# Setup phase of the attention kernel: placing of the clock-warming matmuls, the value-sum and router-sum products, and the bias assembly on VectorE

A Trainium2 kernel in raw Bass, reviewed for correctness before it was run.

## The reference

~~~python
import numpy as np
import jax
import jax.numpy as jnp
def _softmax(x, axis=-1):
    return jax.nn.softmax(x, axis=axis)
def _gelu(x):
    return jax.nn.gelu(x, approximate=True)
def _silu(x):
    return jax.nn.silu(x)
def _sigmoid(x):
    return jax.nn.sigmoid(x)
def _layernorm(x, axis=-1, eps=1e-05):
    m = jnp.mean(x, axis=axis, keepdims=True)
    v = jnp.var(x, axis=axis, keepdims=True)
    return (x - m) / jnp.sqrt(v + eps)
def _scatter_add(tgt, idx, src, axis=0):
    return tgt.at[idx].add(src)
def _segment_sum(src, seg, n):
    return jax.ops.segment_sum(src, seg, n)
kernel_name = 'mk_seq_postln_d1_jaxref_r8_70a1f8'
def setup_inputs(seed: int=0):
    np.random.seed(seed)
    _w = jnp.asarray
    def _L0_attn_setup():
        import jax, jax.numpy as jnp
        import numpy as np
        LN_EPS = 1e-05
        key = jax.random.key(seed)
        ks = jax.random.split(key, 5)
        B, S, E, H = (4, 128, 128, 16)
        sd = E ** (-0.5)
        return {'x': jax.random.normal(ks[0], (B, S, E), jnp.float32), 'Wq': jax.random.normal(ks[1], (E, E), jnp.float32) * sd, 'Wk': jax.random.normal(ks[2], (E, E), jnp.float32) * sd, 'Wv': jax.random.normal(ks[3], (E, E), jnp.float32) * sd, 'bias_table': jax.random.normal(ks[4], (2 * S - 1, H), jnp.float32) * 0.02, 'ln_gamma': jnp.ones((E,), jnp.float32), 'ln_beta': jnp.zeros((E,), jnp.float32)}
    _L0_attn_in = _L0_attn_setup()
    def _L0_ffn_setup():
        import jax, jax.numpy as jnp
        import numpy as np
        B, T, D, FF, E, TOP_K = (8, 256, 128, 512, 8, 2)
        key = jax.random.key(seed)
        kx, kr, k1, k2 = jax.random.split(key, 4)
        x = jax.random.normal(kx, (B, T, D), dtype=jnp.float32)
        Wr = jax.random.normal(kr, (E, D), dtype=jnp.float32) * 0.02
        W1 = jax.random.normal(k1, (E, D, FF), dtype=jnp.float32) * 0.02
        W2 = jax.random.normal(k2, (E, FF, D), dtype=jnp.float32) * 0.02
        return {'x': x, 'Wr': Wr, 'W1': W1, 'W2': W2}
    _L0_ffn_in = _L0_ffn_setup()
    _d = {'L0_attn_x': _L0_attn_in['x'], 'L0_attn_Wq': _L0_attn_in['Wq'], 'L0_attn_Wk': _L0_attn_in['Wk'], 'L0_attn_Wv': _L0_attn_in['Wv'], 'L0_attn_bias_table': _L0_attn_in['bias_table'], 'L0_attn_ln_gamma': _L0_attn_in['ln_gamma'], 'L0_attn_ln_beta': _L0_attn_in['ln_beta'], 'L0_ffn_Wr': _L0_ffn_in['Wr'], 'L0_ffn_W1': _L0_ffn_in['W1'], 'L0_ffn_W2': _L0_ffn_in['W2']}
    _x0 = _d['L0_attn_x']
    _d['L0_attn_x'] = jax.random.normal(jax.random.fold_in(jax.random.key(seed), 1), (2, 1024, 128), dtype=_x0.dtype)
    del _x0
    return _d
def reference(L0_attn_x, L0_attn_Wq, L0_attn_Wk, L0_attn_Wv, L0_attn_bias_table, L0_attn_ln_gamma, L0_attn_ln_beta, L0_ffn_Wr, L0_ffn_W1, L0_ffn_W2):
    def _L0_attn_ref(x, Wq, Wk, Wv, bias_table, ln_gamma, ln_beta):
        import jax, jax.numpy as jnp
        import numpy as np
        LN_EPS = 1e-05
        B, S, E = x.shape
        H = bias_table.shape[1]
        d = E // H
        scale = E ** (-0.5)
        q = (x @ Wq.T).reshape(B, S, H, d).transpose(0, 2, 1, 3)
        k = (x @ Wk.T).reshape(B, S, H, d).transpose(0, 2, 1, 3)
        v = (x @ Wv.T).reshape(B, S, H, d).transpose(0, 2, 1, 3)
        attn = jax.nn.softmax(jnp.einsum('bhsd,bhtd->bhst', q, k) * scale, axis=-1)
        rel_idx = jnp.arange(S)[:, None] - jnp.arange(S)[None, :] + (S - 1)
        rel_bias = bias_table[rel_idx].transpose(2, 0, 1)
        attn = attn + rel_bias[None]
        out = jnp.einsum('bhst,bhtd->bhsd', attn, v)
        out = out.transpose(0, 2, 1, 3).reshape(B, S, E)
        mu = out.mean(-1, keepdims=True)
        var = out.var(-1, keepdims=True)
        out = (out - mu) * jax.lax.rsqrt(var + LN_EPS) * ln_gamma + ln_beta
        return out
    def _L0_ffn_ref(x, Wr, W1, W2):
        import jax, jax.numpy as jnp
        import numpy as np
        B, T, D, FF, E, TOP_K = (8, 256, 128, 512, 8, 2)
        Bs, Ts, Ds = x.shape
        Ne = Wr.shape[0]
        xf = x.reshape(-1, Ds)
        N = xf.shape[0]
        logits = xf @ Wr.T
        topk_vals, topk_idx = jax.lax.top_k(logits, TOP_K)
        w = jax.nn.softmax(topk_vals.astype(jnp.float32), axis=-1).astype(x.dtype)
        idx_flat = topk_idx.reshape(-1)
        w_flat = w.reshape(-1)
        sort_idx = jnp.argsort(idx_flat)
        rev = sort_idx // TOP_K
        sw = w_flat[sort_idx]
        perm = xf[rev]
        S = perm.shape[0]
        chunks = perm.reshape(Ne, S // Ne, Ds)
        h = jax.nn.gelu(jnp.einsum('ecd,edf->ecf', chunks, W1), approximate=False)
        eo = jnp.einsum('ecf,efd->ecd', h, W2).reshape(S, Ds)
        out = jnp.zeros((N, Ds), dtype=x.dtype).at[rev].add(eo * sw[:, None])
        return out.reshape(Bs, Ts, Ds)
    x = L0_attn_x
    x = _layernorm(x + _L0_attn_ref(x, L0_attn_Wq, L0_attn_Wk, L0_attn_Wv, L0_attn_bias_table, L0_attn_ln_gamma, L0_attn_ln_beta), axis=-1)
    x = _layernorm(x + _L0_ffn_ref(x, L0_ffn_Wr, L0_ffn_W1, L0_ffn_W2), axis=-1)
    return x
_drawn_inputs = setup_inputs
def setup_inputs(seed=0):
    import zlib
    import numpy as np
    out = dict(_drawn_inputs(seed))
    spreads = {'L0_attn_ln_gamma': (1.0, 0.2), 'L0_attn_ln_beta': (0.0, 0.1)}
    factors = {}
    for name, (base, spread) in spreads.items():
        noise = np.random.default_rng([zlib.crc32(name.encode()), seed]).standard_normal(out[name].shape)
        drawn = base * np.exp(spread * noise) if base else spread * noise
        out[name] = jnp.asarray(drawn.astype(out[name].dtype))
    for name, factor in factors.items():
        out[name] = (out[name] * factor).astype(out[name].dtype)
    return out
~~~

## The kernel before

This version passed the check below.

Parts that the change does not touch are left out, as marked.

~~~python
from contextlib import ExitStack
import numpy as np
import concourse.bass as bass
from concourse import mybir
F32 = mybir.dt.float32
BF16 = mybir.dt.bfloat16
I32 = mybir.dt.int32
U32 = mybir.dt.uint32
ALU = mybir.AluOpType
ACT = mybir.ActivationFunctionType
AX_X = mybir.AxisListType.X
P = 128
B, S, E = 2, 1024, 128
H = 16
D = E // H
N = B * S
NT = N // P
TABLE = 255
SCALE = float(E) ** -0.5
LN_EPS = 1e-5
NE, FF = 8, 512
CHUNK = 2 * N // NE
FC = FF // P
Q_PARTS = [0, 0, 0, 1, 1, 2]
K_PARTS = [0, 1, 2, 0, 1, 0]
ROWS = D * len(Q_PARTS)
MROWS = 3
HROWS = 64
KROWS = ROWS + MROWS
PAIRS = H // 2
HALF = 512
GH = 4
NG = H // GH
KC = S // P
UNITS = B * (S // HALF) * NG
GROUP = 3
TILES = [(c, hh) for c in range(KC) for hh in range(GH)]
GROUPS = [TILES[i:i + GROUP] for i in range(0, len(TILES), GROUP)]
GPU = len(GROUPS)
RING = 4
ITER_UNITS = NG
ITERS = UNITS // ITER_UNITS
GPI = GPU * ITER_UNITS
ST = HALF // P
VW = 32
ROWF = E + 1
UNIT_DMAS = 5
ROUTE_UNIT = 1
ZROWS = 4
V_ITER = 15
CONST_STEPS = 22
SAFE = 36.0
def build(nc, x_rows, x_t, w_qkv_t, bias_toeplitz, bias_last, gamma, beta, wr_t, w1, w2, out):
    ctx = ExitStack()
    with ctx:
        def sb(name, shape, dt=F32):
            return ctx.enter_context(nc.sbuf_tensor(name, shape, dt))
        def psum(name, shape, dt=F32):
            return ctx.enter_context(nc.psum_tensor(name, shape, dt))
        def sem(name):
            return ctx.enter_context(nc.semaphore(name))
        q_op = nc.dram_tensor("q_op", (B, PAIRS, 2, KROWS, S), BF16, kind="Internal").ap()
        k_op = nc.dram_tensor("k_op", (B, PAIRS, 2, KROWS, S), BF16, kind="Internal").ap()
        by_rank = nc.dram_tensor("by_rank", (NE * N, ROWF), F32, kind="Internal").ap()
        by_slot = nc.dram_tensor("by_slot", (2 * N, E), F32, kind="Internal").ap()
# ... lines 66 to 69 left out
        is_safe = sb("is_safe", [1, 1], I32)
        row_max = sb("row_max", [P, GH * KC])
        neg_max = sb("neg_max", [GH * KC, 2, P])
        max_part = sb("max_part", [GH * KC, MROWS, P], BF16)
        xt_sb = sb("xt_sb", [P, N])
        wqkv_sb = sb("wqkv_sb", [P, 3 * E])
        part = [sb(f"part{j}", [P, 2, N], BF16) for j in range(3)]
        resid = sb("resid", [P, 2, HALF])
        v_aug = sb("v_aug", [P, B * KC, H * VW])
        toep = sb("toep", [P, H, 2 * P])
        last_bc = sb("last_bc", [P, E])
        gamma_bc = sb("gamma_bc", [P, E])
        beta_bc = sb("beta_bc", [P, E])
        xb = sb("xb", [P, NT, E])
        wr_sb = sb("wr_sb", [P, NE])
        wr_c = sb("wr_c", [P, NE])
        ident = sb("ident", [P, P])
        ones = sb("ones", [P, P])
        tri = sb("tri", [P, P], BF16)
        ones_bf = sb("ones_bf", [P, P], BF16)
        pad_rows = sb("pad_rows", [B * PAIRS * 2, 2, HALF], BF16)
        zero_fill = sb("zero_fill", [P, ZROWS * ROWF])
        vsum = sb("vsum", [P, B, 3, E])
        ubase = sb("ubase", [P, B, 3, E])
        corr_t = sb("corr_t", [P, B * NG, 2 * P])
        bias_out = sb("bias_out", [P, NT, E])
        q_g = [sb(f"q_g{i}", [P, 2, HALF], BF16) for i in range(2)]
        k_g = [sb(f"k_g{i}", [P, 2, S], BF16) for i in range(2)]
        v_g = [sb(f"v_g{i}", [P, KC, GH * VW]) for i in range(2)]
        probs = sb("probs", [P, RING, GROUP, HALF])
        out_t = [sb(f"out_t{i}", [P, HALF]) for i in range(2)]
# ... lines 101 to 159 left out
        part1_ready = sem("part1_ready")
        resid_ready = sem("resid_ready")
        part2_ready = sem("part2_ready")
        part3_ready = sem("part3_ready")
# ... lines 164 to 177 left out
        v_copied = sem("v_copied")
        vsum_ready = sem("vsum_ready")
        base_ready = sem("base_ready")
        corr_ready = sem("corr_ready")
        corr_copied = sem("corr_copied")
# ... lines 183 to 232 left out
        SETUP_SLOTS = [scores[i // 3][:, i % 3, :] for i in range(6)] + [bank[0][:], bank[1][:]]
# ... lines 234 to 246 left out
        def _(sp):
# ... lines 248 to 251 left out
            sp.dma_start(toep[:], bias_toeplitz).then_inc(aux_loaded[0], 16)
            sp.dma_start(last_bc[:], bias_last.broadcast_to([P, E])).then_inc(aux_loaded[4], 16)
            for j, ready in enumerate((part1_ready, part2_ready, part3_ready)):
                sp.wait_ge(ready, 4)
# ... lines 256 to 261 left out
            with sp.Fori(0, B) as b:
                sp.wait_ge(batch_stored, b + 1)
                settle(sp)
                with sp.Fori(0, S // HALF) as half:
                    for g in range(NG):
                        i = g % 2
                        sp.wait_ge(unit_done, sp.snap(b * (NG * S // HALF) + half * NG + g + 1))
                        qs = bass.ds(half * HALF, HALF)
                        for a in range(2):
# ... lines 271 to 273 left out
                            sp.dma_start(q_g[i][rows, :, :], q_op[bass.ds(b, 1), 2 * g:2 * g + 2, a, :, qs]
                                         .rearrange("o p r s -> r (o p) s")).then_inc(operands_loaded[i], 16)
                        sp.dma_start(v_g[i][:], v_aug[:, bass.ds(b * KC, KC), g * GH * VW:(g + 1) * GH * VW]
                                     ).then_inc(operands_loaded[i], 16)
            with sp.Fori(0, NE // 2) as c2:
# ... lines 279 to 299 left out
        def _(pool):
# ... lines 301 to 307 left out
            for i, op in enumerate((q_op, k_op)):
                pool.dma_start(op.rearrange("b p a r s -> (b p a) r s")[:, ROWS:KROWS, :]
                               .rearrange("x r (h s) -> x (r h) s", s=HALF),
                               pad_rows[:, i:i + 1, :].broadcast_to([B * PAIRS * 2, MROWS * S // HALF, HALF])
                               ).then_inc(pads_stored, 16)
            step(nc.gpsimd.memset(ones[:], 1.0))
            step(nc.gpsimd.memset(ident[:], 0.0))
            step(nc.gpsimd.memset(ones_bf[:], 1.0))
# ... lines 316 to 324 left out
            va = v_aug[:].rearrange("p c (h w) -> p c h w", w=VW)
            step(nc.gpsimd.memset(va[:, 0:KC, :, D:VW], 0.0))
            step(nc.gpsimd.memset(va[:, KC:, :, D:VW], 0.0))
            pool.wait_ge(const_step, 14)
            step(nc.gpsimd.memset(va[:, :, :, D:D + 1], 1.0))
            step(nc.gpsimd.memset(expo[:], -0.5))
            step(nc.gpsimd.iota(iota8[:], pattern=[[0, ST], [1, NE]], base=0, channel_multiplier=0,
                                allow_small_or_imprecise_dtypes=True))
            step(nc.gpsimd.iota(ids[:], pattern=[[1, 2], [2 * P, NT]], base=0, channel_multiplier=2))
            step(nc.gpsimd.iota(slot_j[:], pattern=[[P, 4 * NE]], base=0, channel_multiplier=1,
                                allow_small_or_imprecise_dtypes=True))
            step(nc.gpsimd.memset(carry[:], 0.0))
            step(nc.gpsimd.memset(carry_bf[:], 0.0))
# ... lines 338 to 346 left out
            pool.dma_start(xb[:], x_rows.rearrange("(t p) d -> p t d", p=P)).then_inc(aux_loaded[1], 16)
            pool.dma_start(gamma_bc[:], gamma.broadcast_to([P, E])).then_inc(aux_loaded[2], 16)
            pool.dma_start(beta_bc[:], beta.broadcast_to([P, E])).then_inc(aux_loaded[3], 16)
            pool.wait_ge(aux_loaded[1], 16)
            pool.wait_ge(aux_loaded[3], 16)
            nc.gpsimd.tensor_tensor(xb[:], xb[:], beta_bc[:].unsqueeze(1).broadcast_to([P, NT, E]), ALU.add
                                    ).then_inc(xb_ready, 1)
            fill = by_rank.rearrange("(p f r) d -> p f (r d)", p=P, r=ZROWS)
            n_fill = fill.shape[1]
            for i in range(2):
                pool.wait_ge(operands_loaded[i], 2 * UNIT_DMAS * 16)
                pool.dma_start(fill[:, i * n_fill // 2:(i + 1) * n_fill // 2, :],
                               zero_fill[:].unsqueeze(1).broadcast_to([P, n_fill // 2, ZROWS * ROWF])
                               ).then_inc(rank_zeroed, 16)
            pool.sem_inc(pay_free, 1)
# ... lines 362 to 370 left out
            G_ITER = 5
# ... lines 372 to 403 left out
            def scatter(i, c):
                for t in range(4):
                    pool.indirect_dma_start(out=by_slot, in_=y_g[i][:, t, :], in_offset=None,
                                            out_offset=bass.IndirectOffsetOnAxis(ap=sidx[i][:, t:t + 1], axis=0)
                                            ).then_inc(slots_sent[i], 16)
            def work_off(i, c, base, turned=True, ahead=True):
                if turned:
                    pool.wait_ge(xg_turned, c + 2)
# ... lines 412 to 451 left out
        def _(act):
            act.dma_start(wr_sb[:], wr_t).then_inc(aux_loaded[5], 16)
            for i in range(9):
                if i < 8:
                    act.wait_ge(proj_ready, i + 1)
                    nc.scalar.copy(piece(0, i), SETUP_SLOTS[i]).then_inc(part1_ready, 1)
                if i > 0:
                    act.wait_ge(resid_ready, i)
                    nc.scalar.copy(piece(1, i - 1), resid[:, (i - 1) % 2, :]).then_inc(part2_ready, 1)
            for i in range(4):
                act.wait_ge(v_ready, i + 1)
                nc.scalar.copy(v_aug[:, 4 * i:4 * i + 4, :].rearrange("p c (h w) -> p c h w", w=VW)[:, :, :, 0:D],
                               SETUP_SLOTS[i].rearrange("p (c h d) -> p c h d", c=4, d=D)).then_inc(v_copied, 1)
            for n in range(B * NG):
                act.wait_ge(corr_ready, n + 1)
                nc.scalar.copy(corr_t[:, n, :], bank[n % 2][:, 0:2 * P]).then_inc(corr_copied, 1)
            act.wait_ge(safe_known, 1)
            with act.If(act.value_load(is_safe[:]) == 0):
# ... lines 470 to 472 left out
                with act.Fori(0, B) as b:
                    for g in range(NG):
                        for a in range(2):
                            rows = slice(a * HROWS, a * HROWS + KROWS)
                            for op, to in ((k_op, max_k), (q_op, max_q)):
                                act.dma_start(to[rows, :, :],
                                              op[bass.ds(b, 1), 2 * g:2 * g + 2, a].rearrange("o p r s -> r (o p) s")
                                              ).then_inc(max_loaded, 16)
                        act.wait_ge(max_split, act.snap(b * NG + g + 1))
                        for j in range(MROWS):
                            act.dma_start(q_op[bass.ds(b, 1), 2 * g:2 * g + 2, :, ROWS + j, :]
                                          .rearrange("o p a (t s) -> (o p a) t s", s=P),
                                          max_part[:, j, :]).then_inc(max_stored, 16)
                        act.wait_ge(max_stored, act.snap(b * (NG * MROWS * 16) + (g + 1) * MROWS * 16))
                    settle(act)
                for i in range(2):
                    for a in range(2):
                        act.dma_start(q_g[i][a * HROWS:a * HROWS + KROWS, :, :],
                                      q_op[0, 2 * i:2 * i + 2, a, :, 0:HALF].rearrange("p r s -> r p s")
                                      ).then_inc(max_loaded, 16)
                act.wait_ge(max_loaded, B * NG * 64 + 64)
            act.sem_inc(maxima_known, 1)
            with act.Fori(0, ITERS) as it:
                for n in range(GPI):
                    size = len(GROUPS[n % GPU])
                    act.wait_ge(scores_ready, act.snap(it * GPI + n + 1))
                    nc.scalar.activation(probs[:, n % RING, 0:size, :], scores[n % 2][:, 0:size, :], ACT.Exp,
                                         scale=SCALE).then_inc(probs_ready, 1)
            act.wait_ge(gap_ready, 1)
            nc.scalar.activation(e_gap[:], gap[:], ACT.Exp).then_inc(e_ready, 1)
            act.wait_ge(const_step, CONST_STEPS)
            nc.scalar.activation(act_spare[:], ones[:, 0:1], ACT.Gelu)
            with act.Fori(0, NE // 2) as c2:
                for i in range(2):
                    for f in range(FC):
                        act.wait_ge(hidden_ready, act.snap(c2 * (2 * FC) + i * FC + f + 1))
                        nc.scalar.activation(h_t[i][:, f, :], SETUP_SLOTS[f], ACT.Gelu).then_inc(gelu_done, 1)
            act.wait_ge(weights_ready, 1)
            for q in range(4):
                act.wait_ge(slots_loaded[q], 16)
                for t in range(ST * q, ST * (q + 1)):
                    ins = nc.scalar.activation(slots[:, t, 0:E], slots[:, t, 0:E], ACT.Identity,
                                               scale=w_pair[:, 0, t:t + 1])
                ins.then_inc(slot0_weighted, 1)
            for q in range(4):
                act.wait_ge(shift_ready, q + 1)
                for t in range(ST * q, ST * (q + 1) if q < 3 else NT - ST // 2):
                    ins = nc.scalar.activation(x1_all[:, t, :], x1_all[:, t, :], ACT.Identity,
                                               bias=shift[:, t:t + 1], scale=rstd[:, t:t + 1])
                ins.then_inc(out_ready, 1)
        @block.tensor
        def _(pe):
            pe.sem_inc(unit_done, 2)
            pe.sem_inc(chunk_done, 2)
            pe.wait_ge(wx_loaded[4], 16)
            def keep_clock_up(n):
                for _ in range(n):
                    nc.tensor.matmul(bank[1][:], ones_bf[:], part[0][:, 0, 0:HALF], start=True, stop=True)
            for i in range(8):
                b, t, th = i // 4, i % 2, i // 2 % 2
                if t == 0:
                    pe.wait_ge(wx_loaded[2 * b + th], 16)
                tok = b * S + th * HALF
                nc.tensor.matmul(SETUP_SLOTS[i], wqkv_sb[:, t * E:(t + 1) * E], xt_sb[:, tok:tok + HALF],
                                 start=True, stop=True).then_inc(proj_ready, 1)
            for i in range(4):
                pe.wait_ge(resid_ready, i + 1)
                for c in range(4):
                    tok = (4 * i + c) * P
                    last = nc.tensor.matmul(SETUP_SLOTS[i][:, c * E:(c + 1) * E], xt_sb[:, tok:tok + P],
                                            wqkv_sb[:, 2 * E:3 * E], start=True, stop=True)
                last.then_inc(v_ready, 1)
            pe.wait_ge(const_step, CONST_STEPS)
            pe.wait_ge(aux_loaded[0], 16)
            pe.wait_ge(aux_loaded[5], 16)
            for b in range(B):
                for g in range(NG):
                    n = b * NG + g
                    if n == 0:
                        pe.wait_ge(resid_ready, 8)
                    if g == 0:
                        pe.wait_ge(v_copied, 2 * (b + 1))
                    if n == NG:
                        pe.wait_ge(bound_ready, 1)
                        nc.tensor.matmul(SETUP_SLOTS[4][0:1, 0:P], bound[:], ident[:], start=True, stop=True
                                         ).then_inc(bound_turned, 1)
                    if n >= 2:
                        pe.wait_ge(corr_copied, n - 1)
                    if n == NG + 2:
                        for bb in range(B):
                            pe.wait_ge(vsum_ready, bb + 1)
                            last = nc.tensor.matmul(SETUP_SLOTS[2 + 3 * bb][:, 0:3 * E], ones[:],
                                                    vsum[:, bb].rearrange("p k e -> p (k e)"), start=True, stop=True)
                        last = nc.tensor.matmul(SETUP_SLOTS[5][:, 3 * E:3 * E + NE], ones[:], wr_sb[:],
                                                start=True, stop=True)
                        last.then_inc(base_ready, 1)
                    for kc, cols in ((KC - 1, slice(0, 2 * P)), (KC - 2, slice(P, 2 * P))):
                        for hh in range(GH):
                            h = GH * g + hh
                            last = nc.tensor.matmul(bank[n % 2][32 * hh:32 * hh + VW, 0:cols.stop - cols.start],
                                                    v_aug[:, b * KC + kc, h * VW:(h + 1) * VW], toep[:, h, cols],
                                                    start=(kc == KC - 1), stop=(kc == KC - 2))
                    last.then_inc(corr_ready, 1)
            for b in range(B):
                pe.wait_ge(corr_copied, NG * (b + 1))
                if b == 1:
                    pe.wait_ge(safe_known, 1)
                for g in range(NG):
                    for st in range(2):
                        last = nc.tensor.transpose(scores[b][:, st, g * P:(g + 1) * P],
                                                   corr_t[:, b * NG + g, st * P:(st + 1) * P], ident[:])
                last.then_inc(corr_turned, 1)
            keep_clock_up(14)
            pe.wait_ge(bias_ready, 2)
            pe.wait_ge(wr_centred, 1)
            def score_group(n, i, k, u):
                if k == 0:
                    pe.wait_ge(operands_loaded[i], u)
                for j, (c, hh) in enumerate(GROUPS[k]):
                    pair, a = hh // 2, hh % 2
                    rows = slice(a * HROWS, (a + 1) * HROWS)
                    last = nc.tensor.matmul(scores[n % 2][:, j, :], k_g[i][rows, pair, c * P:(c + 1) * P],
                                            q_g[i][rows, pair, :], start=True, stop=True)
                last.then_inc(scores_ready, 1)
            def value_group(n, i, k):
                for j, (c, hh) in enumerate(GROUPS[k]):
                    last = nc.tensor.matmul(bank[i][32 * hh:32 * hh + VW, :], v_g[i][:, c, hh * VW:(hh + 1) * VW],
                                            probs[:, n % RING, j, :], start=(c == 0), stop=(c == KC - 1))
                if k == GPU - 1:
                    last.then_inc(unit_done, 1)
            def turn_outputs(u, it, wait):
                i = u % 2
                pe.wait_ge(out_copied, wait)
                for st in range(ST):
                    last = nc.tensor.transpose(bank[i][:, st * P:(st + 1) * P], out_t[i][:, st * P:(st + 1) * P],
                                               ident[:])
                last.then_inc(out_turned, 1)
            def turn_y(it, units_read):
                pe.wait_ge(y_ln_ready, it + 1)
                pe.wait_ge(out_read, units_read + 1)
                for t in range(ST):
                    last = nc.tensor.transpose(bank[0][:, t * P:(t + 1) * P], y_ln[:, t, :], ident[:])
                last.then_inc(y_ln_turned, 1)
            def route_logits(it):
                pe.wait_ge(y_ln_t_copied, it + 1)
                for t in range(ST):
                    last = nc.tensor.matmul(bank[0][:, t * NE:(t + 1) * NE], y_ln_t[:, t * P:(t + 1) * P], wr_c[:],
                                            start=True, stop=True)
                last.then_inc(logits_ready, 1)
            def route_ranks(it):
                pe.wait_ge(mask_ready, it + 1)
                for t in range(ST):
                    o = bank[0][:, t * NE:(t + 1) * NE]
                    nc.tensor.matmul(o, ones_bf[:], carry_bf[:], start=True, stop=False)
                    for s in range(t):
                        nc.tensor.matmul(o, ones_bf[:], mask[:, s, :], start=False, stop=False)
                    last = nc.tensor.matmul(o, tri[:], mask[:, t, :], start=False, stop=True)
                last.then_inc(ranks_ready, 1)
            def unit(u, it, hooks=(), ahead=True):
                i = u % 2
                hooks = dict(hooks)
                for k in range(GPU):
                    n = u * GPU + k
# ... lines 636 to 651 left out
            with pe.If(pe.value_load(is_safe[:]) == 0):
                with pe.Fori(0, B * NG) as n:
                    pe.wait_ge(max_loaded, pe.snap(n * 64 + 64))
                    for j in range(GH * KC):
                        pair, a, st = j // KC // 2, j // KC % 2, j % KC
                        rows = slice(a * HROWS, a * HROWS + ROWS)
                        pe.wait_ge(max_taken, pe.snap(n * (GH * KC) + j + 1))
                        for c in range(2):
                            last = nc.tensor.matmul(scores[j % 2][:, c, :], max_q[rows, pair, st * P:(st + 1) * P],
                                                    max_k[rows, pair, c * HALF:(c + 1) * HALF], start=True, stop=True)
                        last.then_inc(max_scores, 1)
                    pe.wait_ge(max_taken, pe.snap(n * (GH * KC) + GH * KC + 2))
                    nc.tensor.transpose(bank[0][0:GH * KC, 0:P], row_max[:], ident[:]).then_inc(max_turned, 1)
            pe.wait_ge(operands_loaded[0], UNIT_DMAS * 16)
            pe.wait_ge(maxima_known, 1)
            for k in range(2):
                for_k = GROUPS[k]
                for j, (c, hh) in enumerate(for_k):
                    pair, a = hh // 2, hh % 2
                    rows = slice(a * HROWS, (a + 1) * HROWS)
                    last = nc.tensor.matmul(scores[k][:, j, :], k_g[0][rows, pair, c * P:(c + 1) * P],
                                            q_g[0][rows, pair, :], start=True, stop=True)
                last.then_inc(scores_ready, 1)
            unit(0, 0)
# ... lines 676 to 690 left out
            pe.wait_ge(rows_ready, ITERS)
            nc.tensor.matmul(bank[0][:, 0:NE], ones_bf[:], carry_bf[:], start=True, stop=True).then_inc(counts_ready, 1)
            def turn_rows(i, c, n):
                pe.wait_ge(gathered[i], n)
                for t in range(4):
                    last = nc.tensor.transpose(bank[i][:, t * P:(t + 1) * P], xg[i][:, t, 0:E], ident[:])
                last.then_inc(xg_turned, 1)
            def first_product(i, c, n):
                pe.wait_ge(w_loaded[i], n)
                pe.wait_ge(xg_copied, c + 1)
                for f in range(FC):
                    nc.tensor.matmul(SETUP_SLOTS[f], w1_g[i][:, f * P:(f + 1) * P], xg_t[i], start=True, stop=True
                                     ).then_inc(hidden_ready, 1)
            def second_product(i, c, n):
                pe.wait_ge(gelu_done, n)
                for f in range(FC):
                    last = nc.tensor.matmul(SETUP_SLOTS[4], w2_g[i][:, f, :], h_t[i][:, f, :],
                                            start=(f == 0), stop=(f == FC - 1))
                last.then_inc(chunk_done, 1)
            def turn_out(c):
                pe.wait_ge(y_copied, c + 1)
                for t in range(4):
                    last = nc.tensor.transpose(SETUP_SLOTS[5][:, t * P:(t + 1) * P], y_t[:, t * P:(t + 1) * P], ident[:])
                last.then_inc(y_turned, 1)
            def chunk(i, c, last=False):
# ... lines 716 to 723 left out
            pe.wait_ge(slots_known, 1)
            pe.wait_ge(rows_sent, UNITS // NG * 2 * ST * 16)
            keep_clock_up(16)
            turn_rows(0, 0, 64)
            first_product(0, 0, 32)
            with pe.Fori(0, NE // 2 - 1) as c2:
                for i in range(2):
                    chunk(i, pe.snap(c2 * 2 + i))
            chunk(0, NE - 2)
            chunk(1, NE - 1, last=True)
        @block.vector
        def _(dve):
            dve.sem_inc(out_read, 1)
            dve.sem_inc(ranks_read, 1)
            steps = [0]
            def own(ins, base=0):
                steps[0] += 1
                ins.then_inc(v_step, 1)
                dve.wait_ge(v_step, base + steps[0])
            for i in range(9):
                if i < 8:
                    dve.wait_ge(part1_ready, i + 1)
                    if i >= 2:
                        dve.wait_ge(part3_ready, i - 1)
                    nc.vector.tensor_tensor(resid[:, i % 2, :], SETUP_SLOTS[i], piece(0, i), ALU.subtract
                                            ).then_inc(resid_ready, 1)
                if i > 0:
                    dve.wait_ge(part2_ready, i)
                    nc.vector.tensor_tensor(piece(2, i - 1), resid[:, (i - 1) % 2, :], piece(1, i - 1), ALU.subtract
                                            ).then_inc(part3_ready, 1)
            for t in range(2):
                ins = nc.vector.tensor_reduce(qk_max[:, t:t + 1], part[0][:, t, :], AX_X, ALU.max,
                                              apply_absolute_value=True)
            own(ins)
            nc.vector.tensor_tensor(bound[:], qk_max[:, 0:1], qk_max[:, 1:2], ALU.mult).then_inc(bound_ready, 1)
            dve.wait_ge(const_step, CONST_STEPS)
            for b in range(B):
                dve.wait_ge(v_copied, 2 * (b + 1))
                va = v_aug[:, b * KC:(b + 1) * KC, :].rearrange("p c (h w) -> p h w c", w=VW)
                vs = [vsum[:, b, k].rearrange("p (h d) -> p h d", d=D) for k in range(3)]
                own(nc.vector.tensor_reduce(vs[0], va[:, :, 0:D, 0:KC - 2], AX_X, ALU.add))
                own(nc.vector.tensor_tensor(vs[1], vs[0], va[:, :, 0:D, KC - 2], ALU.add))
                nc.vector.tensor_tensor(vs[2], vs[1], va[:, :, 0:D, KC - 1], ALU.add).then_inc(vsum_ready, 1)
            dve.wait_ge(bound_turned, 1)
            own(nc.vector.tensor_reduce(head_bound[:], SETUP_SLOTS[4][0:1, 0:P].rearrange("p (h d) -> p h d", d=D),
                                        AX_X, ALU.add))
            own(nc.vector.tensor_reduce(bound_max[:], head_bound[:], AX_X, ALU.max))
            nc.vector.tensor_scalar(is_safe[:], bound_max[:], SAFE / (SCALE * 1.01), None, ALU.is_le
                                    ).then_inc(safe_known, 1)
            dve.wait_ge(base_ready, 1)
            dve.wait_ge(aux_loaded[4], 16)
            nc.vector.scalar_tensor_tensor(out=wr_c[:], in0=SETUP_SLOTS[5][:, 3 * E:3 * E + NE], scalar=-1.0 / E,
                                           in1=wr_sb[:], op0=ALU.mult, op1=ALU.add).then_inc(wr_centred, 1)
            for b in range(B):
                own(nc.vector.tensor_tensor(ubase[:, b], SETUP_SLOTS[2 + 3 * b][:, 0:3 * E].rearrange("p (k e) -> p k e", k=3),
                                            last_bc[:].unsqueeze(1).broadcast_to([P, 3, E]), ALU.mult))
            for b in range(B):
                ins = nc.vector.tensor_copy(bias_out[:, b * KC + 2:(b + 1) * KC, :],
                                            ubase[:, b, 2:3, :].broadcast_to([P, KC - 2, E]))
            own(ins)
            for b in range(B):
                dve.wait_ge(corr_turned, b + 1)
                nc.vector.tensor_tensor(
                    bias_out[:, b * KC:b * KC + 2, :].rearrange("p t (h d) -> p t h d", d=D),
                    scores[b][:, 0:2, :].rearrange("p t (h w) -> p t h w", w=VW)[:, :, :, 0:D],
                    ubase[:, b, 0:2, :].rearrange("p t (h d) -> p t h d", d=D), ALU.add).then_inc(bias_ready, 1)
            dve.sem_inc(max_taken, 2)
            dve.wait_ge(safe_known, 1)
            with dve.If(dve.value_load(is_safe[:]) == 0):
                with dve.Fori(0, B * NG) as n:
                    for j in range(GH * KC):
                        dve.wait_ge(max_scores, dve.snap(n * (GH * KC) + j + 1))
                        nc.vector.tensor_reduce(row_max[:, j:j + 1], scores[j % 2][:, 0:2, :].rearrange("p c s -> p (c s)"),
                                                AX_X, ALU.max).then_inc(max_taken, 1)
                    dve.wait_ge(max_turned, dve.snap(n + 1))
                    nc.vector.tensor_scalar(neg_max[:, 0, :], bank[0][0:GH * KC, 0:P], -1.0, None, ALU.mult
                                            ).then_inc(max_step, 1)
                    dve.wait_ge(max_step, dve.snap(n * 4 + 1))
                    nc.vector.tensor_copy(max_part[:, 0, :], neg_max[:, 0, :]).then_inc(max_step, 1)
                    dve.wait_ge(max_step, dve.snap(n * 4 + 2))
                    nc.vector.tensor_tensor(neg_max[:, 1, :], neg_max[:, 0, :], max_part[:, 0, :], ALU.subtract
                                            ).then_inc(max_step, 1)
                    dve.wait_ge(max_step, dve.snap(n * 4 + 3))
                    nc.vector.tensor_copy(max_part[:, 1, :], neg_max[:, 1, :]).then_inc(max_step, 1)
                    dve.wait_ge(max_step, dve.snap(n * 4 + 4))
                    nc.vector.tensor_tensor(max_part[:, 2, :], neg_max[:, 1, :], max_part[:, 1, :], ALU.subtract
                                            ).then_inc(max_split, 1)
            def read_unit(u, it):
                i = u % 2
                dve.wait_ge(unit_done, it * ITER_UNITS + u + 3)
                nc.vector.tensor_copy(out_t[i][:], bank[i][:]).then_inc(out_copied, 1)
                dve.wait_ge(out_turned, it * ITER_UNITS + u + 1)
                turned = bank[i][:].rearrange("p (t h w) -> p t h w", t=ST, w=VW)
                own(nc.vector.reciprocal(rden[:], turned[:, :, :, D]), base[0])
                nc.vector.tensor_tensor(
                    attn[:, :, u * GH * D:(u + 1) * GH * D].rearrange("p t (h d) -> p t h d", d=D),
                    turned[:, :, :, 0:D], rden[:].unsqueeze(3).broadcast_to([P, ST, GH, D]), ALU.mult
                ).then_inc(out_read, 1)
            base = [0]
            def statistics(src, n, at=0):
                for t in range(n):
                    ins = nc.vector.bn_stats(stats[:, at + t, :], src(t))
                own(ins, base[0])
                settle(dve)
                for t in range(n):
                    ins = nc.vector.bn_aggr(mv[:, at + t, :], stats[:, at + t, :])
                ins.then_inc(var_ready, 1)
            def normalise(out_ap, src, n, at=0):
                for t in range(n):
                    ins = nc.vector.tensor_scalar(out_ap(t), src(t), mv[:, at + t, 0:1], rstd[:, at + t:at + t + 1],
                                                  ALU.subtract, ALU.mult)
                return ins
            def first_norm(it):
                dve.wait_ge(out_read, it * ITER_UNITS + ITER_UNITS + 1)
                own(nc.vector.tensor_tensor(attn[:], attn[:], bias_out[:, bass.ds(it * ST, ST), :], ALU.add), base[0])
                statistics(lambda t: attn[:, t, :], ST)
                dve.wait_ge(var_ready, it * 2 + 1)
# ... lines 841 to 859 left out
            def route(it):
# ... lines 861 to 870 left out
                nc.vector.tensor_tensor(vals[:, :, bass.ds(it * ST, ST)], top8[:, :, 0:2].rearrange("p t k -> p k t"),
                                        rstd[:, 0:ST].unsqueeze(1).broadcast_to([P, 2, ST]), ALU.mult)
                own(nc.vector.tensor_copy(idx_f[:], idx8[:, :, 0:2].rearrange("p t k -> p k t")), base[0])
                for k in range(2):
                    ins = nc.vector.tensor_tensor(onehot[:, k], iota8[:],
                                                  idx_f[:, k].unsqueeze(2).broadcast_to([P, ST, NE]), ALU.is_equal)
                own(ins, base[0])
                nc.vector.tensor_tensor(mask[:], onehot[:, 0], onehot[:, 1], ALU.add).then_inc(mask_ready, 1)
# ... lines 879 to 932 left out
            def copy_y(i, c, first=False):
                dve.wait_ge(chunk_done, c + 3)
                nc.vector.tensor_copy(y_t, SETUP_SLOTS[4]).then_inc(y_copied, 1)
                dve.wait_ge(y_turned, c + 1)
                if not first:
                    dve.wait_ge(slots_sent[i], c * 32 - 32 * i)
                nc.vector.tensor_copy(y_g[i], SETUP_SLOTS[5].rearrange("p (t d) -> p t d", d=E)).then_inc(y_ready, 1)
            copy_rows(0, 0)
            for c in range(2):
                copy_rows(1 - c, c + 1)
                copy_y(c, c, first=True)
            with dve.Fori(1, NE // 2 - 1) as c2:
                for i in range(2):
# ... lines 946 to 968 left out
_SHAPES = [("out_0_dram", (N, E))]
def kernel(**inputs):
# ... lines 971 to 989 left out
    args = [nc.dram_tensor(n, a.shape, mybir.dt.from_np(a.dtype), kind="ExternalInput").ap() for n, a in arrays.items()]
    out = nc.dram_tensor("out_y", (N, E), F32, kind="ExternalOutput").ap()
# ... lines 992 to 995 left out
~~~

## The change

The setup phase is rearranged so that TensorE spends less time waiting before the main loop. A short burst of four dummy matmuls now runs before the Toeplitz correction products, where TensorE would otherwise wait for `toep`, and the burst of 14 before the main loop is dropped. The value-sum and router-sum products move out of the correction loop to just after it. VectorE makes the additions that raise `bias_ready` before it fills the remaining tiles of `bias_out`, so TensorE is released earlier.

~~~diff
--- before.py
+++ after.py
@@ -542,8 +542,10 @@
                     last = nc.tensor.matmul(SETUP_SLOTS[i][:, c * E:(c + 1) * E], xt_sb[:, tok:tok + P],
                                             wqkv_sb[:, 2 * E:3 * E], start=True, stop=True)
                 last.then_inc(v_ready, 1)
             pe.wait_ge(const_step, CONST_STEPS)
+            pe.wait_ge(resid_ready, 8)
+            keep_clock_up(4)
             pe.wait_ge(aux_loaded[0], 16)
             pe.wait_ge(aux_loaded[5], 16)
             for b in range(B):
                 for g in range(NG):
@@ -557,23 +559,22 @@
                         nc.tensor.matmul(SETUP_SLOTS[4][0:1, 0:P], bound[:], ident[:], start=True, stop=True
                                          ).then_inc(bound_turned, 1)
                     if n >= 2:
                         pe.wait_ge(corr_copied, n - 1)
-                    if n == NG + 2:
-                        for bb in range(B):
-                            pe.wait_ge(vsum_ready, bb + 1)
-                            last = nc.tensor.matmul(SETUP_SLOTS[2 + 3 * bb][:, 0:3 * E], ones[:],
-                                                    vsum[:, bb].rearrange("p k e -> p (k e)"), start=True, stop=True)
-                        last = nc.tensor.matmul(SETUP_SLOTS[5][:, 3 * E:3 * E + NE], ones[:], wr_sb[:],
-                                                start=True, stop=True)
-                        last.then_inc(base_ready, 1)
                     for kc, cols in ((KC - 1, slice(0, 2 * P)), (KC - 2, slice(P, 2 * P))):
                         for hh in range(GH):
                             h = GH * g + hh
                             last = nc.tensor.matmul(bank[n % 2][32 * hh:32 * hh + VW, 0:cols.stop - cols.start],
                                                     v_aug[:, b * KC + kc, h * VW:(h + 1) * VW], toep[:, h, cols],
                                                     start=(kc == KC - 1), stop=(kc == KC - 2))
                     last.then_inc(corr_ready, 1)
+            for bb in range(B):
+                pe.wait_ge(vsum_ready, bb + 1)
+                last = nc.tensor.matmul(SETUP_SLOTS[2 + 3 * bb][:, 0:3 * E], ones[:],
+                                        vsum[:, bb].rearrange("p k e -> p (k e)"), start=True, stop=True)
+            last = nc.tensor.matmul(SETUP_SLOTS[5][:, 3 * E:3 * E + NE], ones[:], wr_sb[:],
+                                    start=True, stop=True)
+            last.then_inc(base_ready, 1)
             for b in range(B):
                 pe.wait_ge(corr_copied, NG * (b + 1))
                 if b == 1:
                     pe.wait_ge(safe_known, 1)
@@ -581,9 +582,8 @@
                     for st in range(2):
                         last = nc.tensor.transpose(scores[b][:, st, g * P:(g + 1) * P],
                                                    corr_t[:, b * NG + g, st * P:(st + 1) * P], ident[:])
                 last.then_inc(corr_turned, 1)
-            keep_clock_up(14)
             pe.wait_ge(bias_ready, 2)
             pe.wait_ge(wr_centred, 1)
             def score_group(n, i, k, u):
                 if k == 0:
@@ -777,17 +777,17 @@
             for b in range(B):
                 own(nc.vector.tensor_tensor(ubase[:, b], SETUP_SLOTS[2 + 3 * b][:, 0:3 * E].rearrange("p (k e) -> p k e", k=3),
                                             last_bc[:].unsqueeze(1).broadcast_to([P, 3, E]), ALU.mult))
             for b in range(B):
-                ins = nc.vector.tensor_copy(bias_out[:, b * KC + 2:(b + 1) * KC, :],
-                                            ubase[:, b, 2:3, :].broadcast_to([P, KC - 2, E]))
-            own(ins)
-            for b in range(B):
                 dve.wait_ge(corr_turned, b + 1)
                 nc.vector.tensor_tensor(
                     bias_out[:, b * KC:b * KC + 2, :].rearrange("p t (h d) -> p t h d", d=D),
                     scores[b][:, 0:2, :].rearrange("p t (h w) -> p t h w", w=VW)[:, :, :, 0:D],
                     ubase[:, b, 0:2, :].rearrange("p t (h d) -> p t h d", d=D), ALU.add).then_inc(bias_ready, 1)
+            for b in range(B):
+                ins = nc.vector.tensor_copy(bias_out[:, b * KC + 2:(b + 1) * KC, :],
+                                            ubase[:, b, 2:3, :].broadcast_to([P, KC - 2, E]))
+            own(ins)
             dve.sem_inc(max_taken, 2)
             dve.wait_ge(safe_known, 1)
             with dve.If(dve.value_load(is_safe[:]) == 0):
                 with dve.Fori(0, B * NG) as n:
~~~

## The check

The check is the build for the chip, then a run in the instruction-level simulator with its race detector on. The run must end, and the outputs must be finite and agree with the reference within bounds. The ways it can end:

A. it passes
B. a data race: two accesses to the same memory (SBUF, PSUM or DRAM) that nothing orders, a PSUM bank conflict among them
C. a semaphore race: a wait that different increments can meet, or an increment or clear that is not ordered with a wait and can change what the wait sees
D. deadlock or hang: instructions wait on each other for ever, whether the build finds the cycle, the simulator stops, or the run times out
E. NaN or inf turns up in an output or on the way
F. wrong values: finite, but they differ from the reference by more than the check allows
G. a read of memory that was never written or still holds another tile's data, or an access out of bounds
H. the build refuses the kernel: no space, an operand or instruction that the hardware rules do not allow, or a check of the builder such as low-precision accumulation
I. the chip stops the program with an error

## The review, before the run

`SETUP_SLOTS` 0–2 are the three banks of `scores[0]`, 3–5 those of `scores[1]`, 6 is `bank[0]` and 7 is `bank[1]`.

**New `keep_clock_up(4)`.**
- It overwrites slot 7, which held projection 7. The readers were ScalarE's eighth `piece(0, i)` copy and VectorE's eighth subtract. VectorE waits `part1_ready` 8 before that subtract, and the subtract raises `resid_ready` to 8, so the new `pe.wait_ge(resid_ready, 8)` covers both readers.
- The same chain covers the moving operand `part[0][:, 0, 0:HALF]`, because all eight copies into `part[0]` are finished.
- `ones_bf` is covered by `pe.wait_ge(const_step, CONST_STEPS)`.
- The next write of `bank[1]` is correction n = 1 on the same in-order engine. It opens each quadrant with `start=True`, so stale written-bits do not survive, and it overwrites the data in its columns. The Trainium skill's PSUM page gives exactly this clearing by bank and quadrant.
- ScalarE reads `bank[1]` only after `corr_ready` 2.
- The wait cannot deadlock. The eight residual steps need only `proj_ready` 8 and the ScalarE/VectorE exchange, and TensorE has already issued all eight projections.

**Removed `keep_clock_up(14)`.**
- Nothing read its output. The value products write all four 32-row strips of `bank[1]` with `start` at c = 0.
- ScalarE's last read there, n = 7, is ordered by `pe.wait_ge(corr_copied, NG * (b + 1))` with value 8.

**Moved base products (slots 2 and 5).**
- Slot 2 last held V projection 2, and `v_copied` 4 is waited at n = 4. Slot 5 last held projection 5, covered by `resid_ready` 8.
- `vsum` is covered by `vsum_ready` 1 and 2, `ones` by `const_step`, and `wr_sb` by `aux_loaded[5]`.
- The second product in slot 5 writes columns 384–391 with `start=True`. That clears bits but leaves the data in columns 0–383, and no later accumulation needs those bits.
- VectorE may be reading slot 4 for `head_bound` at that time, which is a different bank.
- The transposes that follow write slots 0, 1, 3 and 4, while VectorE reads 2 and 5. Slot 4 is guarded by `pe.wait_ge(safe_known, 1)` at b = 1.

**Deadlock.**
- The correction loop needs `bound_ready` and `corr_copied` up to 6. VectorE raises `bound_ready` before any wait on a result of this loop, and ScalarE feeds `corr_copied` from `corr_ready` alone.
- VectorE raises `vsum_ready` twice before `bound_turned`, which comes from n = 4. It then blocks on `base_ready`, now raised after n = 7, and nothing in n = 4..7 needs VectorE past that point.
- `corr_turned` 1 and 2 follow `base_ready` on TensorE, with `safe_known` already raised. `bias_ready` 2 then releases TensorE. No cycle exists.

**Reordered VectorE block; this deserves the least trust.**
- `bias_ready` 2 used to imply that all of `bias_out` was filled. It now implies only tiles 0–1 of each batch.
- The visible consumer is `first_norm`, on VectorE, after `own(ins)` has waited for the last copy. The visible `bias_ready` waiter, TensorE, never reads `bias_out`.
- TensorE uses `bias_ready` to reuse slots 0–5. Both `ubase` products are finished by `own` before the additions, so slots 2 and 5 are read, and `wr_centred` covers the router columns. The additions themselves read slots 0, 1, 3 and 4.
- The delayed copies read `ubase` in SBUF and write tiles 2–7 of each batch, disjoint from the additions.
- The additions carry no `own`. VectorE still reaches `first_norm` only through `unit_done`, which TensorE raises after its `bias_ready` wait, as before.

**Counts.** The number of `own` calls is unchanged, so later `v_step` thresholds hold. `base_ready`, `wr_centred`, `bias_ready` and `corr_ready` keep 1, 1, 2 and 8 increments, each from one engine. The second wait on `resid_ready` 8 is redundant.

**Unsafe branch.** Its TensorE writes to `scores` still follow `bias_ready` 2, and `max_taken` still gets its initial 2.

**Numerics, shapes and space.** Every operand, slice and dtype is as before, and there is no new allocation. Values do not change.

The remaining risk is an alias or consumer in the omitted lines.

A 0.93, B 0.03, C 0.01, D 0.01, E 0.003, F 0.007, G 0.005, H 0.003, I 0.002.

Forecast: A.

## The result

The version passed the check.

## An earlier try

An earlier version of this change failed with a data race:

~~~text
PsumBankConflict: PSUM bank conflict (core 0): PE WRITE(scores0) and the earlier DVE READ(scores0) both use PSUM bank 2, partitions 0-31, and nothing orders them: the earlier instruction is DVE instruction #30 and engine PE is only synchronized with DVE instructions through #25. Two engines may not access one 2048-byte PSUM bank within the same 32-partition quadrant at the same time, reads included and whether or not their bytes overlap (here partitions 0-127 on DVE and 0-127 on PE): the bank is one single-ported RAM per partition and the hardware does not arbitrate. On trn2 the NEFF runs to completion and NRT reports TRAINIUM_NC_ERROR_TYPE_PSUM_COLLISION (NRT_EXEC_COMPLETED_WITH_ERR, code 1004), a colliding read can return corrupted data and a colliding Activation or DVE write is mostly dropped; measured for every pairing of a PE write, an Activation read or write and a DVE read or write in one block, clean across quadrants and across banks. Order the two with a semaphore wait, or put them on different banks. (neuron-cc's scheduler fences such pairs, in a pass concourse does not run; Tile serializes the accesses to each PSUM bank.)
[cut]
~~~

From that version to this one:

~~~diff
--- before.py
+++ after.py
@@ -561,25 +561,25 @@
                     if n >= 2:
                         pe.wait_ge(corr_copied, n - 1)
                     for kc, cols in ((KC - 1, slice(0, 2 * P)), (KC - 2, slice(P, 2 * P))):
                         for hh in range(GH):
                             h = GH * g + hh
                             last = nc.tensor.matmul(bank[n % 2][32 * hh:32 * hh + VW, 0:cols.stop - cols.start],
                                                     v_aug[:, b * KC + kc, h * VW:(h + 1) * VW], toep[:, h, cols],
                                                     start=(kc == KC - 1), stop=(kc == KC - 2))
                     last.then_inc(corr_ready, 1)
-                for bb in range(B):
-                    pe.wait_ge(vsum_ready, bb + 1)
-                    last = nc.tensor.matmul(SETUP_SLOTS[2 + 3 * bb][:, 0:3 * E], ones[:],
-                                            vsum[:, bb].rearrange("p k e -> p (k e)"), start=True, stop=True)
-                last = nc.tensor.matmul(SETUP_SLOTS[5][:, 3 * E:3 * E + NE], ones[:], wr_sb[:],
-                                        start=True, stop=True)
-                last.then_inc(base_ready, 1)
+            for bb in range(B):
+                pe.wait_ge(vsum_ready, bb + 1)
+                last = nc.tensor.matmul(SETUP_SLOTS[2 + 3 * bb][:, 0:3 * E], ones[:],
+                                        vsum[:, bb].rearrange("p k e -> p (k e)"), start=True, stop=True)
+            last = nc.tensor.matmul(SETUP_SLOTS[5][:, 3 * E:3 * E + NE], ones[:], wr_sb[:],
+                                    start=True, stop=True)
+            last.then_inc(base_ready, 1)
             for b in range(B):
                 pe.wait_ge(corr_copied, NG * (b + 1))
                 if b == 1:
                     pe.wait_ge(safe_known, 1)
                 for g in range(NG):
                     for st in range(2):
                         last = nc.tensor.transpose(scores[b][:, st, g * P:(g + 1) * P],
                                                    corr_t[:, b * NG + g, st * P:(st + 1) * P], ident[:])
                 last.then_inc(corr_turned, 1)
~~~

## Which parts matter

Each of these was run through the same check:

- the change without its part at lines 546 to 546 (from `pe.wait_ge(aux_loaded[0], 16)`) of the kernel before: passed the check
- the change without its part at lines 561 to 568 (from `if n == NG + 2:`) of the kernel before: failed with a data race ("PsumBankConflict: PSUM bank conflict (core 0): PE WRITE(scores0) and the earlier DVE READ(scores0) both use PSUM bank 2, partitions 0-31, and nothing orders them: the earlier instruction is DVE instruction #30 and engine PE is only synchronized with DVE instructions through #25. Two engines may not access one 2048-byte PSUM bank within the same 32-partition quadrant at the same time, reads included and whether or not their bytes overlap (here partitions 0-127 on DVE and 0-127 on PE): the bank is one single-ported RAM per partition and the hardware does n")
- the change without its part at lines 576 to 576 (from `for b in range(B):`) of the kernel before: deadlocked ("DeadlockException: Deadlock detected! / simulate(): machine quiescent with 6 timeline(s) still parked — deadlock: /   core 0 I-1358: parked on SemWait { wait: SyncWait { sync_type: semaphore, id: 140, ant_name: Some("bias_ready"), wait_mode: sem_ge_imm, wait_value: Some(2), wait_reg: None }, receive_overhead_ns: 12 }")

## Why

The riskiest place is the pair of value-sum products and the router-sum product, now issued once after the correction loops. They write `SETUP_SLOTS[2 + 3 * bb]`, which is slots 2 and 5, the third slots of `scores[0]` and `scores[1]`. VectorE reads them after `dve.wait_ge(base_ready, 1)`: first the `wr_c` operation on slot 5, then the two `ubase` products on slots 2 and 5.

**One issue, one signal.** The wait just before these products on TensorE is on `vsum_ready` alone. That orders them behind the `vsum` writes, but not behind VectorE's later reads of the slots. The design therefore rests on the block running once, before those reads.

- In the passing version the products stand outside both loops, and `last.then_inc(base_ready, 1)` fires once.
- The transposes that follow write slots 0, 1, 3 and 4. While VectorE reads slots 2 and 5, TensorE leaves them alone.
- The next writes to slots 2 and 5 come after `pe.wait_ge(bias_ready, 2)` and `pe.wait_ge(wr_centred, 1)`. Each `ubase` product is wrapped in `own`, so it has completed before either addition raises `bias_ready`.

**The slip that breaks it.** The earlier try indented the block one level deeper, inside `for b in range(B)`. It then ran after n = 3 and again after n = 7. The first run raised `base_ready` to 1, which let VectorE go on to read slot 2. The second run wrote slot 2 with its `vsum_ready` waits already met.

The tool's numbers fit a count from one of VectorE's compute instructions:

- the residual loop gives 16;
- the two `qk_max` reductions and `bound` reach 19;
- the six `vsum` operations reach #25, the second increment of `vsum_ready`;
- `head_bound`, `bound_max`, `is_safe` and `wr_c` are 26 to 29;
- #30 is the `ubase` product for b = 0, which reads slot 2.

TensorE was "only synchronized with DVE instructions through #25", exactly what `vsum_ready` gives.

The run that kept the old block at `if n == NG + 2:` beside the new one failed with the same message. It again issues the products twice, after the waits at n = 6 and after n = 7. So removing the old copy is necessary.

**The opposite slip.** Without the new block, nothing raises `base_ready`. In code order, VectorE's wait on `base_ready` precedes its additions, and TensorE's `pe.wait_ge(bias_ready, 2)` follows its transposes. TensorE waits for VectorE's additions, and VectorE waits for an increment that no longer exists. This is a missing signal rather than a cycle. The message shows one of six parked timelines, the `bias_ready` wait; VectorE's place comes from the code.

**The new burst.** `keep_clock_up(4)` overwrites `bank[1]`, slot 7, and reads `part[0]`. `pe.wait_ge(resid_ready, 8)` covers the last reads of slot 7, because VectorE's eighth subtract itself follows `part1_ready` 8. The run without both added lines passed, so they are not needed for correctness. The burst without its wait was not run. The last wait on `resid_ready` in front of it, for 4, would not cover slot 7.

**VectorE's reorder.** `bias_ready` 2 no longer implies that tiles 2 to 7 of each batch are filled. TensorE, the visible waiter, does not read `bias_out`. `first_norm` reads it on VectorE, after the `own(ins)` of the last copy. For the additions, the order runs through `bias_ready`, TensorE and `unit_done`.

**What stays open.** The reorder and the removal of `keep_clock_up(14)` were each present in the passing version, but reverting either alone was not run. Nothing shown says whether the branch for `is_safe` equal to 0 was taken.

## On a chip

The pass says nothing of speed on a chip, where the Trainium skill's TensorE page describes a clock that is halved until about 3.4 µs of sustained activity. By that page's cold figure of 426.7 ns for 512 columns, the four dummy matmuls fill only about 1.7 µs by themselves, so whether the array is warm at the main loop without the burst of 14 rests on the surrounding work. No chip run or timing is shown.

## The review in hindsight

The forecast was right. The deciding step was under the moved products: "The transposes that follow write slots 0, 1, 3 and 4, while VectorE reads 2 and 5", together with the count that `base_ready` keeps one increment. The earlier try broke the second: it raised `base_ready` twice, and its second issue wrote slot 2 with nothing ordering it after VectorE's read. The deadlock walk was also right in tying VectorE's block on `base_ready` to an increment raised after n = 7.

One weighting is not borne out by the runs shown. The review says the reordered VectorE block "deserves the least trust", yet both data races shown lie at the base products. The code gave the reason beforehand: the wait just before the products is on `vsum_ready` alone, so nothing holds TensorE back from issuing them again while VectorE reads slot 2. The review counted one increment but did not say that safety depends on the block running once. Its remark that the second `resid_ready` 8 wait is redundant agrees with the code, where the same wait stands at n = 0.

## What to carry to other kernels

When a producer block moves into, out of or past a loop, count how often it runs in the new place and check that the old copy is gone. A block guarded only by its inputs being ready may be safe once and race on a second issue, because nothing makes it wait for the readers of its first output. With no issue at all, and no other increment of its signal, its consumer waits for ever. For PSUM, check by bank and quadrant, reads included, as the Trainium skill's PSUM page requires.
